# A change to a kernel

A Trainium2 kernel in raw Bass. Each change is traced through the code before it is run; then its result is given, and at the end why.

## The inputs

From the reference program:

~~~python
kernel_name = 'mk_early_fusion_d2_tok_img768_r4_163ef3'
~~~

The reference program's inputs, by name, type and shape:

~~~text
x: float32 [2, 32, 128, 128]
txt: float32 [2, 77, 192]
L0_tok_conv_w: float32 [128, 32, 8, 8]
L0_tok_conv_b: float32 [128]
L0_tok_ln1_g: float32 [2, 128]
L0_tok_ln1_b: float32 [2, 128]
L0_tok_qkv_w: float32 [2, 128, 1536]
L0_tok_out_w: float32 [2, 512, 128]
L0_tok_out_b: float32 [2, 128]
L0_tok_ln2_g: float32 [2, 128]
L0_tok_ln2_b: float32 [2, 128]
L0_tok_ff1_w: float32 [2, 128, 512]
L0_tok_ff1_b: float32 [2, 512]
L0_tok_ff2_w: float32 [2, 512, 128]
L0_tok_ff2_b: float32 [2, 128]
L0_tok_lnf_g: float32 [128]
L0_tok_lnf_b: float32 [128]
L0_tok_head_w: float32 [128, 192]
L0_tok_head_b: float32 [192]
L0_attn_W_qkv: float32 [576, 192]
L0_attn_b_qkv: float32 [576]
L0_ffn_ln1_g: float32 [192]
L0_ffn_ln1_b: float32 [192]
L0_ffn_qkv_w: float32 [576, 192]
L0_ffn_proj_w: float32 [192, 192]
L0_ffn_proj_b: float32 [192]
L0_ffn_ln2_g: float32 [192]
L0_ffn_ln2_b: float32 [192]
L0_ffn_gate_w: float32 [8, 192]
L0_ffn_gate_b: float32 [8]
L0_ffn_w1: float32 [8, 768, 192]
L0_ffn_b1: float32 [8, 768]
L0_ffn_w2: float32 [8, 192, 768]
L0_ffn_b2: float32 [8, 192]
L1_attn_Wq: float32 [192, 48]
L1_attn_Wkv: float32 [192, 384]
L1_attn_Wproj: float32 [192, 192]
L1_attn_bproj: float32 [192]
L1_ffn_v_w: float32 [192]
L1_ffn_v_b: float32 []
L1_ffn_gate_w: float32 [192, 8]
L1_ffn_gate_b: float32 [8]
L1_ffn_w1: float32 [8, 192, 768]
L1_ffn_b1: float32 [8, 768]
L1_ffn_w2: float32 [8, 768, 192]
L1_ffn_b2: float32 [8, 192]
L1_ffn_out_w: float32 [2, 192]
L1_ffn_out_b: float32 [192]
L1_ffn_bk_scale: float32 [192]
~~~

## The kernel

This version passes the check below. Parts that the changes do not touch are left out, as marked.

~~~python
import concourse.bass as bass
from concourse import mybir
from contextlib import ExitStack
F32 = mybir.dt.float32
F32R = mybir.dt.float32r
U32 = mybir.dt.uint32
ALU = mybir.AluOpType
ACT = mybir.ActivationFunctionType
AX = mybir.AxisListType
B = 2
TOK = 256
TXT = 77
N = TOK + TXT
NP = N + 1
COLS = B * NP
KP = 2048 // 128
D = 128
INNER = 512
DH = 64
LAYERS = 2
C = 192
CH = 96
ROWS = (128, 128, TXT)
NT = 3 * B
HEADS = 12
HD = 16
PAIRS = HEADS // 2
EXPERTS = 8
HID = 768
HC = HID // 128
EPS = 1e-5
G1 = 2
HG = 4
PROJ_BANKS = (2, 3, 0, 6, 7, 4)
LOGIT_BANKS = ((2, 7), (7, 7))
HD1 = C // (G1 * HG)
TURN_AT, PROJECT_AT, MIX_AT, GATE_AT = 5, 8, 17, 22
CL = 19
CN = 18
SL = CL * CN
CHAINS = 2 * B
ARENA = 35840
ALL, IMAGE = tuple(range(NT)), ((0, 1, 2), (3, 4, 5))
LN_TAGS = [(f"t{l}{name}_{b}", (2 * b, 2 * b + 1)) for l in range(LAYERS) for name in ("ln1", "ln2") for b in range(B)]
LN_TAGS += [(f"tlnf_{b}", (2 * b, 2 * b + 1)) for b in range(B)]
LN_TAGS += [("ret", ALL), ("ffn0", ALL), ("ln1", ALL), ("ln2_0", IMAGE[0]), ("ln2_1", IMAGE[1]),
            ("att1_0", IMAGE[0]), ("att1_1", IMAGE[1]), ("ffn1", ALL)]
LN_TILES = dict(LN_TAGS)
LN_ORDER = {tag: n for n, (tag, _) in enumerate(LN_TAGS)}
LN_BASE = {tag: sum(len(tiles) for _, tiles in LN_TAGS[:n]) for n, (tag, _) in enumerate(LN_TAGS)}
TURN = {tag: n for n, tag in enumerate(("ret", "proj", "att1"))}
X_TURN = {tag: n for n, tag in enumerate(("ln1", "ln2", "ffn1"))}
def fusion_kernel(nc, a, out):
    ctx = ExitStack()
    with ctx:
        def sb(name, shape, dt=F32):
            return ctx.enter_context(nc.sbuf_tensor(name, shape, dt))
        def sem(name):
            return ctx.enter_context(nc.semaphore(name))
        P = ctx.enter_context(nc.psum_tensor("P", [128, 8, 512], F32))
        ident = sb("ident", [128, 128])
# ... lines 62 to 66 left out
        rows = sb("rows", [128, 7, C])
# ... lines 68 to 76 left out
        gmask = sb("gmask", [CH, HG, HD1])
        outw_rows = sb("outw_rows", [B, 2, B, C])
        yn = sb("yn", [128, NT, C + 64])
        ynt = yn[:, 0:4, 0:D]
        h = sb("h", [128, NT, C])
        tT = sb("tT", [CH, 2, COLS])
        segmax = sb("segmax", [128, 4, 8])
# ... lines 84 to 100 left out
        wret = sb("wret", [CH, 2, 3 * C])
# ... lines 102 to 107 left out
        def place(name, parts, *shape, dt=F32, col=None):
            if col is not None:
                cursor[0] = col
            t = nc.alloc_sbuf_tensor_at(name, [parts, *shape], dt, offset=base + 4 * cursor[0])
            size = 1
            for n in shape:
                size *= n
            cursor[0] += (size + 7) // 8 * 8
            assert cursor[0] <= ARENA
            return t[(slice(None),) * (1 + len(shape))]
# ... lines 118 to 127 left out
        wff1 = place("wff1", 128, LAYERS, 512)
        wff2 = place("wff2", 128, LAYERS, 4, D)
        whead = place("whead", 128, C)
        xt = place("xt", 128, 4, D)
        yT = place("yT", 128, 512)
        qT = place("qT", 128, 4, 512)
        bd = place("bd", 128, B, 4, 128)
# ... lines 135 to 145 left out
        xf = place("xf", 128, 2, COLS)
        x_hi = place("x_hi", 128, 2, COLS, dt=F32R)
        x_lo = place("x_lo", 128, 2, COLS, dt=F32R)
        shared = cursor[0]
        qkT = place("qkT", CH, 4, COLS, col=0)
        sT = place("sT", 128, B * 3, N)
        vtok = place("vtok", 128, NT, C)
        decay = place("decay", 128, 3, N)
        wq_raw = place("wq_raw", 128, 2, 2 * PAIRS * 128)
        vaug = place("vaug", 128, NT, HEADS, 32, col=0)
# ... lines 156 to 161 left out
        wq_hi = place("wq_hi", 128, 2 * PAIRS * 128, dt=F32R, col=expert_col)
        wq_lo = place("wq_lo", 128, 2 * PAIRS * 128, dt=F32R)
        wq_b = place("wq_b", 128, 2 * PAIRS * 128, dt=F32R)
# ... lines 165 to 177 left out
        wva = place("wva", 128, 2, C, col=cursor[0] - HEADS * 128)
# ... lines 179 to 183 left out
        x2 = sums[:, :, 0, :]
# ... lines 185 to 201 left out
        S = {}
        def s(name):
            if name not in S:
                S[name] = sem(name)
            return S[name]
        block = ctx.enter_context(nc.Block())
        def col(i):
            return (i // 3) * NP + (i % 3) * 128
        def layernorm_stats(dve, tag, src):
            tiles = LN_TILES[tag]
            for t in tiles:
                nc.vector.bn_stats(stats[:, t, :], src[:, t, :]).then_inc(s("ln_stats"), 1)
            dve.wait_ge(s("ln_stats"), LN_BASE[tag] + len(tiles))
            for t in tiles:
                nc.vector.bn_aggr(mv[:, t, :], stats[:, t, :]).then_inc(s("ln_mean"), 1)
        def layernorm_apply(dve, tag, dst, src):
            tiles = LN_TILES[tag]
            dve.wait_ge(s("ln_mean"), LN_BASE[tag] + len(tiles))
            dve.wait_ge(s("ln_rstd"), LN_ORDER[tag] + 1)
            for t in tiles:
                if tag in ("ln1", "ln2_0", "ln2_1", "ffn1"):
                    nc.vector.tensor_scalar(dst[:, t, C:], src[:, t, 128:C], mv[:, t, 0:1], rstd[:, t:t + 1], ALU.subtract, ALU.mult)
                nc.vector.tensor_scalar(dst[:, t, 0:src.shape[-1]], src[:, t, :], mv[:, t, 0:1], rstd[:, t:t + 1],
                                        ALU.subtract, ALU.mult).then_inc(s("ln_norm"), 1)
        def layernorm(dve, tag, dst, src):
            layernorm_stats(dve, tag, src)
            layernorm_apply(dve, tag, dst, src)
        def prstd(pool, tag):
            tiles = LN_TILES[tag]
            t = slice(tiles[0], tiles[-1] + 1)
            pool.wait_ge(s("ln_mean"), LN_BASE[tag] + len(tiles))
            nc.gpsimd.tensor_scalar(varr[:, t], mv[:, t, 1], EPS, 0.0, ALU.add, ALU.add).then_inc(s("ln_var"), 1)
            pool.wait_ge(s("ln_var"), LN_ORDER[tag] + 1)
            nc.gpsimd.tensor_tensor(rstd[:, t], varr[:, t], neghalf[:, t], ALU.pow).then_inc(s("ln_rstd"), 1)
# ... lines 236 to 242 left out
        def ttranspose(pe, tag, images=range(B)):
            for b in images:
                for i in IMAGE[b]:
                    if tag == "ret":
                        pe.wait_ge(s("ln_norm"), LN_BASE[tag] + i + 1)
                    elif tag == "att1":
                        pe.wait_ge(s("ln_norm"), LN_BASE["att1_0"] + i + 1)
                    r = ROWS[i % 3]
                    for k in range(2):
                        last = nc.tensor.transpose(P[0:CH, turn_banks(tag, b) + k, (i % 3) * 128:(i % 3) * 128 + r],
                                                   yn[0:r, i, k * CH:(k + 1) * CH], ident[0:r, 0:r])
                last.then_inc(s("turned"), 1)
        def aevacuate(act, tag, images=range(B)):
            for b in images:
                act.wait_ge(s("turned"), B * TURN[tag] + b + 1)
                for k in range(2):
                    nc.scalar.activation(tT[:, k, b * NP:b * NP + N], P[0:CH, turn_banks(tag, b) + k, 0:N], ACT.Copy)\
                        .then_inc(s("turned_out"), 1)
        def turn_banks(tag, b):
            return 4 if (tag, b) == ("proj", 1) else 2 * b
        def stack_bank(u):
            return 2 * (u % 2) if u < PAIRS else 0
        def score_bank(w):
            return 4 + w % 4 if w < 6 * PAIRS else 2 + w % 2
        def xevacuate(act, tag, b, banks, cols):
            for k in range(2):
                src = P[:, banks + k, 0:N]
                for dst, sem_ in ((xf, "xf"), (x_hi, "x_hi")):
                    dst = dst[:, k, b * NP:b * NP + N]
                    if cols is None:
                        last = nc.scalar.activation(dst, src, ACT.Copy)
                    else:
                        last = nc.scalar.activation(dst, src, ACT.Identity, bias=mcols[:, cols + 2 + k:cols + 3 + k],
                                                    scale=mcols[:, cols + k:cols + k + 1])
                    last.then_inc(s(sem_), 1)
        def xlo(dve, tag, b):
            n = 2 * (B * X_TURN[tag] + b + 1)
            dve.wait_ge(s("xf"), n)
            dve.wait_ge(s("x_hi"), n)
            cols = slice(b * NP, (b + 1) * NP)
            nc.vector.tensor_tensor(x_lo[:, :, cols], xf[:, :, cols], x_hi[:, :, cols].bitcast(F32), ALU.subtract)\
                .then_inc(s("x_lo"), 1)
        def xturn(pe, tag, tiles, bank):
            for n, i in enumerate(tiles):
                pe.wait_ge(s("ln_norm"), LN_BASE[tag] + LN_TILES[tag].index(i) + 1)
                r = ROWS[i % 3]
                for k, src in enumerate((yn[0:r, i, 0:128], yn[0:r, i, 128:C + 64])):
                    last = nc.tensor.transpose(P[:, bank + k, n * 128:n * 128 + r], src, ident[0:r, 0:r])
            last.then_inc(s("x_turned"), 1)
# ... lines 292 to 294 left out
            def step(ins):
                count[0] += 1
                ins.then_inc(s("spec_step"), 1)
            def link(ins):
                step(ins)
                pool.wait_ge(s("spec_step"), count[0])
# ... lines 301 to 428 left out
        def weights_hi(act, moe, e, par, which=(0, 1, 2)):
            act.wait_ge(s(f"w_in{par}"), ((e // 2 if isinstance(e, int) else (e - par) // 2) + 1 + moe * (EXPERTS // 2)) * 64)
            pairs = ((w1a_hi[par][:, :], raw1[par][:, 0, :]), (w1b[par][:, :], raw1[par][:, 1, :]),
                     (w2_parts[par][:, :, 0, :], raw2[par][:, :, :]))
            for n in which:
                nc.scalar.activation(*pairs[n], ACT.Copy).then_inc(s("w_hi"), 1)
        def weights_lo(dve, moe, e, par, which=(0, 1, 2)):
            triples = ((w1a_lo[par][:, :], raw1[par][:, 0, :], w1a_hi[par][:, :]),
                       (w1b[par][64:128, :], raw1[par][64:128, 1, :], w1b[par][64:128, :]),
                       (w2_parts[par][:, :, 1, :], raw2[par][:, :, :], w2_parts[par][:, :, 0, :]))
            for n in which:
                dst, src, hi = triples[n]
                dve.wait_ge(s("w_hi"), 3 * (moe * EXPERTS + e) + n + 1)
                nc.vector.tensor_tensor(dst, src, hi.bitcast(F32), ALU.subtract).then_inc(s("w_lo"), 1)
# ... lines 443 to 707 left out
        def _(pool):
# ... lines 709 to 713 left out
            nc.gpsimd.memset(yn[:, :, :], 0.0).then_inc(s("yn_zeroed"), 1)
            nc.gpsimd.memset(lg[:, :, :], 0.0).then_inc(s("pads_zeroed"), 1)
            nc.gpsimd.memset(cw[:, :, :], 0.0).then_inc(s("pads_zeroed"), 1)
            pool.wait_ge(s("neghalf_set"), 1)
            for tag, _ in LN_TAGS:
                if tag.startswith("t"):
                    prstd(pool, tag)
                if tag == "t0ln1_1":
                    pool.wait_ge(s("consts_in"), 16 * 9)
                    nc.gpsimd.tensor_copy(selr[:, :, :], selw[:, :, :]).then_inc(s("selr_set"), 1)
                    pool.wait_ge(s("selr_set"), 1)
            prstd(pool, "ret")
            nc.gpsimd.memset(xf[:, :, :], 0.0).then_inc(s("xf_zeroed"), 1)
            pool.wait_ge(s("xf_zeroed"), 1)
            nc.gpsimd.tensor_copy(x_hi[:, :, :], xf[:, :, :]).then_inc(s("xf_zeroed"), 1)
            pool.wait_ge(s("qk_weights_in"), 16 * 6)
            pool.wait_ge(s("head"), 4)
            nc.gpsimd.tensor_copy(wq_hi, wq_raw[:, 0, :]).then_inc(s("wq_hi"), 1)
            nc.gpsimd.tensor_copy(wq_b, wq_raw[:, 1, :]).then_inc(s("wq_hi"), 1)
            pool.wait_ge(s("wq_hi"), 1)
            nc.gpsimd.tensor_tensor(wq_lo, wq_raw[:, 0, :], wq_hi.bitcast(F32), ALU.subtract).then_inc(s("wq_lo"), 1)
            pool.wait_ge(s("wq_hi"), 2)
            pool.wait_ge(s("wq_lo"), 1)
            nc.gpsimd.tensor_tensor(wq_b[64:128], wq_raw[64:128, 1, :], wq_b[64:128].bitcast(F32), ALU.subtract)\
                .then_inc(s("wq_lo"), 1)
            pool.wait_ge(s("wq_lo"), 2)
            prstd(pool, "ffn0")
            prstd(pool, "ln1")
            pool.wait_ge(s("ret_o"), NT)
            nc.gpsimd.memset(vaug, 0.0).then_inc(s("vaug_zeroed"), 1)
            pool.wait_ge(s("vaug_zeroed"), 1)
            nc.gpsimd.memset(vaug[:, :, :, HD:HD + 1], 1.0).then_inc(s("vaug_ones"), 1)
            nc.gpsimd.memset(sums[:, :, 1, :], 0.0).then_inc(s("sums_zeroed"), 1)
            for tag in ("ln2_0", "ln2_1", "att1_0", "att1_1", "ffn1"):
                prstd(pool, tag)
                if tag == "att1_1":
                    pool.wait_ge(s("mixed_in"), B)
                    nc.gpsimd.memset(sums[:, :, 1, :], 0.0).then_inc(s("sums_zeroed"), 1)
            nc.gpsimd.memset(sa[:, N:SL], 0.0).then_inc(s("sa_zeroed"), 1)
            spectral(pool)
        @block.scalar
        def _(act):
# ... lines 756 to 813 left out
                tok_y(2 * LAYERS, 4 * LAYERS, b)
            act.wait_ge(s("consts_in"), 16 * 9)
            act.wait_ge(s("pads_zeroed"), 4)
            aevacuate(act, "ret")
            for m in range(4):
                for b in range(B):
                    u = m * B + b
                    act.wait_ge(s("ret_qk"), u + 1)
                    nc.scalar.activation(qkT[:, m, b * NP:b * NP + N], P[0:CH, 4 + u % 4, 0:N], ACT.Identity,
                                         bias=chcols[:, m:m + 1]).then_inc(s("ret_qk_out"), 1)
            weights_hi(act, 0, 0, 0)
            act.wait_ge(s("xf_zeroed"), 2)
            for b in range(B):
                act.wait_ge(s("x_turned"), b + 1)
                xevacuate(act, "ln1", b, 2 * b, 0)
            def q_high(u):
                act.wait_ge(s("q_stack"), u + 1)
                nc.scalar.activation(qst[u // PAIRS][:, u % PAIRS, :], P[:, stack_bank(u), 0:NP], ACT.Identity,
                                     scale=signs[:, 0:1]).then_inc(s("q_hi"), 1)
            def k_high(u):
                act.wait_ge(s("k_stack"), u + 1)
                if u >= 2:
                    act.wait_ge(s("k_lo"), u - 1)
                nc.scalar.activation(khi[:, u % 2, :], P[:, stack_bank(u) + 1, 0:NP], ACT.Copy).then_inc(s("k_hi"), 1)
            def max_out(b):
                act.wait_ge(s("att_maxT"), b + 1)
                nc.scalar.activation(mxT[:, b, 0:N], P[0:HEADS, 7 if b == 0 else 0, 0:N], ACT.Copy).then_inc(s("att_max_out"), 1)
                nc.scalar.activation(mxT[:, b, N:NP], ident[0:HEADS, 127:128], ACT.Copy).then_inc(s("att_max_out"), 1)
            q_high(0)
            k_high(0)
            act.wait_ge(s("vaug_ones"), 1)
            for i in range(NT):
                act.wait_ge(s("att_v"), i + 1)
                r = ROWS[i % 3]
                nc.scalar.activation(vaug[0:r, i, :, 0:HD], P[0:r, 4 + i % 4, 0:C].rearrange("p (h d) -> p h d", d=HD), ACT.Copy)\
                    .then_inc(s("att_v_out"), 1)
            for u in range(1, PAIRS + 1):
                q_high(u)
                k_high(u)
            max_out(0)
            for b in range(B):
                if b == 1:
                    max_out(1)
# ... lines 857 to 909 left out
        def _(dve):
            count = [0]
            def step(ins):
                count[0] += 1
                ins.then_inc(s("dve_step"), 1)
            def settle():
                dve.wait_ge(s("dve_step"), count[0])
            def link(ins):
                step(ins)
                settle()
# ... lines 920 to 922 left out
            def tok_normalise(tag, b, row=None):
                layernorm(dve, f"{tag}_{b}", ynt, xt)
                if row is not None:
                    dve.wait_ge(s("ln_norm"), LN_BASE[f"{tag}_{b}"] + 2)
                    step(v.tensor_tensor(xt[:, 2 * b:2 * b + 2, :], xt[:, 2 * b:2 * b + 2, :],
                                         tokrows[:, row, :].unsqueeze(1).broadcast_to([128, 2, D]), ALU.add))
            def tok_add(name, l, b, bank):
                settle()
                dve.wait_ge(s(name), l * B + b + 1)
                link(v.tensor_tensor(xt[:, 2 * b:2 * b + 2, :], xt[:, 2 * b:2 * b + 2, :],
                                     P[:, bank, 0:2 * D].rearrange("p (t d) -> p t d", t=2), ALU.add))
            def tok_maxima(l, b):
                n = l * B + b
# ... lines 936 to 959 left out
            def tok_context(l, b):
# ... lines 961 to 970 left out
                v.tensor_tensor(w2[:, b, :, :], P[:, 4 * b + 1, :].rearrange("p (q d) -> p q d", q=4),
                                ksum[:, :, b].unsqueeze(2).broadcast_to([128, 4, D]), ALU.mult).then_inc(s("tok_w2_out"), 1)
            for b in range(B):
                dve.wait_ge(s("conv"), b + 1)
                link(v.tensor_tensor(xt[:, 2 * b:2 * b + 2, :], P[:, 4 * b:4 * b + 2, 0:D],
                                     tokrows[:, 0, :].unsqueeze(1).broadcast_to([128, 2, D]), ALU.add))
                tok_normalise("t0ln1", b, 1)
            for l in range(LAYERS):
# ... lines 979 to 991 left out
                        tok_normalise("tlnf", b)
            dve.wait_ge(s("h_zeroed"), 1)
            dve.wait_ge(s("consts_in"), 16 * 9)
            for i in range(4):
                dve.wait_ge(s("head"), i + 1)
                link(v.tensor_tensor(h[:, (i // 2) * 3 + i % 2, :], P[:, 4 * (i // 2) + i % 2, 0:C], rows[:, 0, :], ALU.add))
            dve.wait_ge(s("txt_in"), 32)
            layernorm(dve, "ret", yn, h)
            for i in range(NT):
                dve.wait_ge(s("ret_v"), i + 1)
                r = ROWS[i % 3]
                v.tensor_tensor(vtok[0:r, i, :], P[0:r, i % 4, 0:C], rows[0:r, 1, :], ALU.add).then_inc(s("ret_v_out"), 1)
            dve.wait_ge(s("decay_in"), 16)
            for b in range(B):
                for j in range(3):
                    u = b * 3 + j
                    r = ROWS[j]
                    dve.wait_ge(s("ret_scores"), u + 1)
                    v.tensor_tensor(sT[0:r, u, j * 128:N], P[0:r, 4 + u % 4, j * 128:N], decay[0:r, j, j * 128:N], ALU.mult)\
                        .then_inc(s("ret_scores_out"), 1)
            for i in range(NT):
                dve.wait_ge(s("ret_o"), i + 1)
                r = ROWS[i % 3]
                v.tensor_tensor(h[0:r, i, :], h[0:r, i, :], P[0:r, i % 4, 0:C], ALU.add).then_inc(s("ret_o_out"), 1)
            dve.wait_ge(s("ret_o_out"), NT)
            layernorm(dve, "ffn0", x2, h)
            weights_lo(dve, 0, 0, 0)
            dve.wait_ge(s("ln_norm"), LN_BASE["ffn0"] + NT)
            dve.wait_ge(s("turned"), B * TURN["ret"] + B)
            layernorm(dve, "ln1", yn, x2)
            for b in range(B):
                xlo(dve, "ln1", b)
            dve.wait_ge(s("ln_norm"), LN_BASE["ln1"] + NT)
            v.tensor_tensor(x2[:, :, :], x2[:, :, :], rows[:, 2, :].unsqueeze(1).broadcast_to([128, NT, C]), ALU.add)\
                .then_inc(s("proj_bias"), 1)
            def low(u):
                dve.wait_ge(s("q_hi"), u + 1)
                dst, bank = qst[u // PAIRS], stack_bank(u)
                for z in range(2):
                    r = slice(32 + 64 * z, 64 + 64 * z)
                    v.scalar_tensor_tensor(dst[r, u % PAIRS, :], P[r, bank, 0:NP], signs[r, 0:1], dst[r, u % PAIRS, :].bitcast(F32),
                                           ALU.mult, ALU.subtract).then_inc(s("q_lo"), 1)
                dve.wait_ge(s("k_hi"), u + 1)
                v.scalar_tensor_tensor(kst[u // PAIRS][:, u % PAIRS, :], P[:, bank + 1, 0:NP], signs[:, 1:2],
                                       khi[:, u % 2, :].bitcast(F32), ALU.mult, ALU.subtract).then_inc(s("k_lo"), 1)
            def maxima(u, tiles):
                for t in tiles:
                    w, r, head = 6 * u + t, ROWS[t % 3], 2 * (u % PAIRS) + t // 3
                    dve.wait_ge(s("att_scores"), w + 1)
                    v.tensor_reduce(mx[0:r, u // PAIRS, t % 3, head:head + 1], P[0:r, score_bank(w), 0:N], AX.X, ALU.max)\
                        .then_inc(s("att_max"), 1)
            def normalise(grp):
                b, g = grp // 3, grp % 3
                dve.wait_ge(s("att_o_turned"), grp * 3 + 3)
                o = [P[0:ROWS[i], 7, i * 128:(i + 1) * 128].rearrange("p (h e) -> p h e", e=32) for i in range(3)]
                for i in range(3):
                    v.reciprocal(rden[0:ROWS[i], i, :], o[i][:, :, HD]).then_inc(s("att_inverse"), 1)
                for i in range(3):
                    r = ROWS[i]
                    dve.wait_ge(s("att_inverse"), grp * 3 + i + 1)
                    v.tensor_tensor(yn[0:r, b * 3 + i, g * 64:(g + 1) * 64].rearrange("p (h e) -> p h e", e=HD), o[i][:, :, 0:HD],
                                    rden[0:r, i, :].unsqueeze(2).broadcast_to([r, 4, HD]), ALU.mult).then_inc(s("att_o"), 1)
            def add_projected(b):
                for i in IMAGE[b]:
                    dve.wait_ge(s("att_proj"), i + 1)
                    r = ROWS[i % 3]
                    v.tensor_tensor(x2[0:r, i, :], x2[0:r, i, :], P[0:r, PROJ_BANKS[i], 0:C], ALU.add)\
                        .then_inc(s("att_proj_out"), 1)
            low(0)
            for u in range(2 * PAIRS):
                maxima(u, range(4))
                if u + 1 < 2 * PAIRS:
                    low(u + 1)
                maxima(u, (4, 5))
                if u in (PAIRS + 2, PAIRS + 4):
                    normalise((u - PAIRS) // 2 - 1)
            normalise(2)
            dve.wait_ge(s("proj_bias"), 1)
            add_projected(0)
            dve.wait_ge(s("att_proj_out"), 3)
            layernorm_stats(dve, "ln2_0", x2)
# ... lines 1073 to 1167 left out
        def _(pe):
# ... lines 1169 to 1179 left out
            def tok_turn(tag, b):
                for i in range(2):
                    pe.wait_ge(s("ln_norm"), LN_BASE[f"{tag}_{b}"] + i + 1)
                    last = nc.tensor.transpose(P[:, 4 * b + 3, i * 128:(i + 1) * 128], ynt[:, 2 * b + i, :], ident[:, :])
                last.then_inc(s("tok_turned"), 1)
            def tok_tile(b, i):
                return slice((2 * b + i) * 128, (2 * b + i + 1) * 128)
# ... lines 1187 to 1272 left out
            for b in range(B):
                tok_turn("tlnf", b)
                pe.wait_ge(s("tok_y"), 2 * LAYERS * B + b + 1)
                for i in range(2):
                    mm(P[:, 4 * b + i, 0:C], yT[:, tok_tile(b, i)], whead[:, :], start=True, stop=True).then_inc(s("head"), 1)
            pe.wait_ge(s("consts_in"), 16 * 9)
            pe.wait_ge(s("weights_in"), 16 * 2)
            ttranspose(pe, "ret")
            pe.wait_ge(s("turned_out"), 2 * B * TURN["ret"] + 2 * B)
            for i in range(NT):
                r = ROWS[i % 3]
                if i >= 4:
                    pe.wait_ge(s("ret_v_out"), i - 3)
                for k in range(2):
                    last = mm(P[0:r, i % 4, 0:C], tT[:, k, col(i):col(i) + r], wret[:, k, 2 * C:3 * C], start=(k == 0), stop=(k == 1))
                last.then_inc(s("ret_v"), 1)
            for m in range(4):
                for b in range(B):
                    u = m * B + b
                    if u >= 4:
                        pe.wait_ge(s("ret_qk_out"), u - 3)
                    for k in range(2):
                        last = mm(P[0:CH, 4 + u % 4, 0:N], wret[:, k, m * CH:(m + 1) * CH], tT[:, k, b * NP:b * NP + N],
                                  start=(k == 0), stop=(k == 1))
                    last.then_inc(s("ret_qk"), 1)
            pe.wait_ge(s("ret_qk_out"), 8)
            for b in range(B):
                for j in range(3):
                    u = b * 3 + j
                    r = ROWS[j]
                    if u >= 4:
                        pe.wait_ge(s("ret_scores_out"), u - 3)
                    for k in range(2):
                        last = mm(P[0:r, 4 + u % 4, j * 128:N], qkT[:, 2 + k, b * NP + j * 128:b * NP + j * 128 + r],
                                  qkT[:, k, b * NP + j * 128:b * NP + N], start=(k == 0), stop=(k == 1))
                    last.then_inc(s("ret_scores"), 1)
            pe.wait_ge(s("ret_scores_out"), NT)
            pe.wait_ge(s("ret_v_out"), NT)
            for b in range(B):
                for i in range(3):
                    if b * 3 + i >= 4:
                        pe.wait_ge(s("ret_o_out"), b * 3 + i - 3)
                    r = ROWS[i]
                    for j in range(i + 1):
                        last = mm(P[0:r, (b * 3 + i) % 4, 0:C], sT[0:ROWS[j], b * 3 + j, i * 128:i * 128 + r],
                                  vtok[0:ROWS[j], b * 3 + j, :], start=(j == 0), stop=(j == i))
                    last.then_inc(s("ret_o"), 1)
            pe.wait_ge(s("attention_weights_in"), 16 * 5)
            for b in range(B):
                xturn(pe, "ln1", IMAGE[b], 2 * b)
            def stack(u, m):
                before = u - 2 if u < PAIRS else PAIRS - 2 if u == PAIRS else u - 1
                if before >= 0:
                    pe.wait_ge(s("k_lo" if m else "q_lo"), before + 1 if m else 2 * (before + 1))
                f = slice((m * PAIRS + u % PAIRS) * 128, (m * PAIRS + u % PAIRS + 1) * 128)
                cols = slice((u // PAIRS) * NP, (u // PAIRS + 1) * NP)
                for n, (w, x_, k) in enumerate(((wq_hi, x_hi, 0), (wq_hi, x_lo, 0), (wq_lo, x_hi, 0), (wq_b, x_hi, 1), (wq_b, x_lo, 1))):
                    last = mm(P[:, stack_bank(u) + m, 0:NP], w[:, f], x_[:, k, cols], start=(n == 0), stop=(n == 4))
                last.then_inc(s("k_stack" if m else "q_stack"), 1)
            def score(u, t):
                w, i = 6 * u + t, t % 3
                if t == 0:
                    pe.wait_ge(s("q_lo"), 2 * (u + 1))
                    pe.wait_ge(s("k_lo"), u + 1)
                if w < 6 * PAIRS:
                    if w >= 4:
                        pe.wait_ge(s("att_max"), w - 3)
                elif w >= 6 * PAIRS + 2:
                    pe.wait_ge(s("att_max"), w - 1)
                part, b, p = slice(64 * (t // 3), 64 * (t // 3) + 64), u // PAIRS, u % PAIRS
                mm(P[0:ROWS[i], score_bank(w), 0:NP], qst[b][part, p, i * 128:i * 128 + ROWS[i]], kst[b][part, p, :],
                   start=True, stop=True).then_inc(s("att_scores"), 1)
            def turn_maxima(b):
                pe.wait_ge(s("att_max"), (b + 1) * 6 * PAIRS)
                for i in range(3):
                    r = ROWS[i]
# ... lines 1349 to 1367 left out
            def turn_outputs(grp):
# ... lines 1369 to 1373 left out
                for i in range(3):
                    nc.tensor.transpose(P[0:ROWS[i], 7, i * 128:(i + 1) * 128], ao[:, grp % 3, i * 128:i * 128 + ROWS[i]],
                                        ident[:, :]).then_inc(s("att_o_turned"), 1)
            def project(b):
                pe.wait_ge(s("turned_out"), 2 * B * TURN["proj"] + 2 * (b + 1))
                for i in IMAGE[b]:
                    r = ROWS[i % 3]
                    for k in range(2):
                        last = mm(P[0:r, PROJ_BANKS[i], 0:C], tT[:, k, col(i):col(i) + r], wpa[:, k, :], start=(k == 0), stop=(k == 1))
                    last.then_inc(s("att_proj"), 1)
            pe.wait_ge(s("x_lo"), B)
            pe.wait_ge(s("wq_lo"), 2)
            for u in range(2):
                for m in range(2):
                    stack(u, m)
            for i in range(NT):
                r = ROWS[i % 3]
                if i >= 4:
                    pe.wait_ge(s("att_v_out"), i - 3)
                for p, k in ((slice(0, 128), 0), (slice(0, 64), 1)):
                    last = mm(P[0:r, 4 + i % 4, 0:C], xf[p, k, col(i):col(i) + r], wva[p, k, :], start=(k == 0), stop=(k == 1))
                last.then_inc(s("att_v"), 1)
            pe.wait_ge(s("att_v_out"), NT)
            pe.wait_ge(s("selr_set"), 1)
            for u in range(PAIRS):
                if 0 < u < PAIRS - 1:
                    for m in range(2):
                        stack(u + 1, m)
                for t in range(6):
                    score(u, t)
                if u == PAIRS - 1:
                    for m in range(2):
                        stack(PAIRS, m)
            turn_maxima(0)
            for u in range(2 * 3 * HEADS):
                b, t = u // (3 * HEADS), u % (3 * HEADS)
                if t == 0:
# ... lines 1411 to 1505 left out
def kernel(**inputs):
# ... lines 1507 to 1511 left out
    T = np.transpose
# ... lines 1513 to 1524 left out
    decay = np.where(diff >= 0, np.float64(f(0.99)) ** np.maximum(diff, 0), 0.0) / np.sqrt(float(C))
# ... lines 1526 to 1563 left out
    aps = {k[3:]: nc.dram_tensor(k, v.shape, mybir.dt.from_np(v.dtype), kind="ExternalInput").ap() for k, v in arrays.items()}
    out = nc.dram_tensor("out_0", (B, N, C), F32, kind="ExternalOutput").ap()
# ... lines 1566 to 1568 left out
~~~

## The check

Each version is built for the chip and then run in the instruction-level simulator with its race detector on. The run must end, and the outputs must be finite and agree with the reference within bounds. A version can fail by a data race, a semaphore race, a deadlock, NaN or inf, wrong values, a read of memory that it has not written, or a refusal by the build. The simulator fills memory that was never written with NaN and refuses most reads of bytes that still belong to an earlier tile.

## Change 1, to the kernel above

~~~diff
--- before.py
+++ after.py
@@ -43,7 +43,8 @@
 ALL, IMAGE = tuple(range(NT)), ((0, 1, 2), (3, 4, 5))
 LN_TAGS = [(f"t{l}{name}_{b}", (2 * b, 2 * b + 1)) for l in range(LAYERS) for name in ("ln1", "ln2") for b in range(B)]
 LN_TAGS += [(f"tlnf_{b}", (2 * b, 2 * b + 1)) for b in range(B)]
-LN_TAGS += [("ret", ALL), ("ffn0", ALL), ("ln1", ALL), ("ln2_0", IMAGE[0]), ("ln2_1", IMAGE[1]),
+LN_TAGS += [("ret_0", IMAGE[0]), ("ret_1", IMAGE[1]), ("ffn0_0", IMAGE[0]), ("ln1_0", IMAGE[0]), ("ffn0_1", IMAGE[1]),
+            ("ln1_1", IMAGE[1]), ("ln2_0", IMAGE[0]), ("ln2_1", IMAGE[1]),
             ("att1_0", IMAGE[0]), ("att1_1", IMAGE[1]), ("ffn1", ALL)]
 LN_TILES = dict(LN_TAGS)
 LN_ORDER = {tag: n for n, (tag, _) in enumerate(LN_TAGS)}
@@ -219,7 +220,7 @@
             dve.wait_ge(s("ln_mean"), LN_BASE[tag] + len(tiles))
             dve.wait_ge(s("ln_rstd"), LN_ORDER[tag] + 1)
             for t in tiles:
-                if tag in ("ln1", "ln2_0", "ln2_1", "ffn1"):
+                if tag in ("ln1_0", "ln1_1", "ln2_0", "ln2_1", "ffn1"):
                     nc.vector.tensor_scalar(dst[:, t, C:], src[:, t, 128:C], mv[:, t, 0:1], rstd[:, t:t + 1], ALU.subtract, ALU.mult)
                 nc.vector.tensor_scalar(dst[:, t, 0:src.shape[-1]], src[:, t, :], mv[:, t, 0:1], rstd[:, t:t + 1],
                                         ALU.subtract, ALU.mult).then_inc(s("ln_norm"), 1)
@@ -244,7 +245,7 @@
             for b in images:
                 for i in IMAGE[b]:
                     if tag == "ret":
-                        pe.wait_ge(s("ln_norm"), LN_BASE[tag] + i + 1)
+                        pe.wait_ge(s("ln_norm"), LN_BASE["ret_0"] + i + 1)
                     elif tag == "att1":
                         pe.wait_ge(s("ln_norm"), LN_BASE["att1_0"] + i + 1)
                     r = ROWS[i % 3]
@@ -259,11 +260,11 @@
                     nc.scalar.activation(tT[:, k, b * NP:b * NP + N], P[0:CH, turn_banks(tag, b) + k, 0:N], ACT.Copy)\
                         .then_inc(s("turned_out"), 1)
         def turn_banks(tag, b):
-            return 4 if (tag, b) == ("proj", 1) else 2 * b
+            return 0 if tag == "ret" else 4 if (tag, b) == ("proj", 1) else 2 * b
         def stack_bank(u):
             return 2 * (u % 2) if u < PAIRS else 0
         def score_bank(w):
-            return 4 + w % 4 if w < 6 * PAIRS else 2 + w % 2
+            return (4 if w < 6 * PAIRS else 2) + w % 2
         def xevacuate(act, tag, b, banks, cols):
             for k in range(2):
                 src = P[:, banks + k, 0:N]
@@ -722,23 +723,12 @@
                     pool.wait_ge(s("consts_in"), 16 * 9)
                     nc.gpsimd.tensor_copy(selr[:, :, :], selw[:, :, :]).then_inc(s("selr_set"), 1)
                     pool.wait_ge(s("selr_set"), 1)
-            prstd(pool, "ret")
-            nc.gpsimd.memset(xf[:, :, :], 0.0).then_inc(s("xf_zeroed"), 1)
+            nc.gpsimd.memset(xf[:, :, N::NP], 0.0).then_inc(s("xf_zeroed"), 1)
             pool.wait_ge(s("xf_zeroed"), 1)
-            nc.gpsimd.tensor_copy(x_hi[:, :, :], xf[:, :, :]).then_inc(s("xf_zeroed"), 1)
-            pool.wait_ge(s("qk_weights_in"), 16 * 6)
-            pool.wait_ge(s("head"), 4)
-            nc.gpsimd.tensor_copy(wq_hi, wq_raw[:, 0, :]).then_inc(s("wq_hi"), 1)
-            nc.gpsimd.tensor_copy(wq_b, wq_raw[:, 1, :]).then_inc(s("wq_hi"), 1)
-            pool.wait_ge(s("wq_hi"), 1)
-            nc.gpsimd.tensor_tensor(wq_lo, wq_raw[:, 0, :], wq_hi.bitcast(F32), ALU.subtract).then_inc(s("wq_lo"), 1)
-            pool.wait_ge(s("wq_hi"), 2)
-            pool.wait_ge(s("wq_lo"), 1)
-            nc.gpsimd.tensor_tensor(wq_b[64:128], wq_raw[64:128, 1, :], wq_b[64:128].bitcast(F32), ALU.subtract)\
-                .then_inc(s("wq_lo"), 1)
-            pool.wait_ge(s("wq_lo"), 2)
-            prstd(pool, "ffn0")
-            prstd(pool, "ln1")
+            nc.gpsimd.tensor_copy(x_hi[:, :, N::NP], xf[:, :, N::NP]).then_inc(s("xf_zeroed"), 1)
+            pool.wait_ge(s("xf_zeroed"), 2)
+            for tag in ("ret_0", "ret_1", "ffn0_0", "ln1_0", "ffn0_1", "ln1_1"):
+                prstd(pool, tag)
             pool.wait_ge(s("ret_o"), NT)
             nc.gpsimd.memset(vaug, 0.0).then_inc(s("vaug_zeroed"), 1)
             pool.wait_ge(s("vaug_zeroed"), 1)
@@ -814,18 +804,21 @@
                 tok_y(2 * LAYERS, 4 * LAYERS, b)
             act.wait_ge(s("consts_in"), 16 * 9)
             act.wait_ge(s("pads_zeroed"), 4)
-            aevacuate(act, "ret")
-            for m in range(4):
-                for b in range(B):
-                    u = m * B + b
+            aevacuate(act, "ret", (0,))
+            for b in range(B):
+                for m in range(4):
+                    u = 4 * b + m
                     act.wait_ge(s("ret_qk"), u + 1)
-                    nc.scalar.activation(qkT[:, m, b * NP:b * NP + N], P[0:CH, 4 + u % 4, 0:N], ACT.Identity,
+                    nc.scalar.activation(qkT[:, m, b * NP:b * NP + N], P[0:CH, 4 + u % 2, 0:N], ACT.Identity,
                                          bias=chcols[:, m:m + 1]).then_inc(s("ret_qk_out"), 1)
-            weights_hi(act, 0, 0, 0)
+                if b == 0:
+                    aevacuate(act, "ret", (1,))
+                    act.wait_ge(s("qk_weights_in"), 16 * 6)
+                    nc.scalar.activation(wq_hi, wq_raw[:, 0, :], ACT.Copy).then_inc(s("wq_hi"), 1)
+                    nc.scalar.activation(wq_b, wq_raw[:, 1, :], ACT.Copy).then_inc(s("wq_hi"), 1)
             act.wait_ge(s("xf_zeroed"), 2)
-            for b in range(B):
-                act.wait_ge(s("x_turned"), b + 1)
-                xevacuate(act, "ln1", b, 2 * b, 0)
+            act.wait_ge(s("x_turned"), 1)
+            xevacuate(act, "ln1", 0, 0, 0)
             def q_high(u):
                 act.wait_ge(s("q_stack"), u + 1)
                 nc.scalar.activation(qst[u // PAIRS][:, u % PAIRS, :], P[:, stack_bank(u), 0:NP], ACT.Identity,
@@ -841,15 +834,20 @@
                 nc.scalar.activation(mxT[:, b, N:NP], ident[0:HEADS, 127:128], ACT.Copy).then_inc(s("att_max_out"), 1)
             q_high(0)
             k_high(0)
-            act.wait_ge(s("vaug_ones"), 1)
-            for i in range(NT):
-                act.wait_ge(s("att_v"), i + 1)
-                r = ROWS[i % 3]
-                nc.scalar.activation(vaug[0:r, i, :, 0:HD], P[0:r, 4 + i % 4, 0:C].rearrange("p (h d) -> p h d", d=HD), ACT.Copy)\
-                    .then_inc(s("att_v_out"), 1)
             for u in range(1, PAIRS + 1):
                 q_high(u)
                 k_high(u)
+                if u == 2:
+                    act.wait_ge(s("x_turned"), 2)
+                    xevacuate(act, "ln1", 1, 6, 0)
+                if 3 <= u <= 5:
+                    act.wait_ge(s("vaug_ones"), 1)
+                    for i in (2 * u - 6, 2 * u - 5):
+                        act.wait_ge(s("att_v"), i + 1)
+                        r = ROWS[i % 3]
+                        nc.scalar.activation(vaug[0:r, i, :, 0:HD], P[0:r, 6 + i % 2, 0:C].rearrange("p (h d) -> p h d", d=HD), ACT.Copy)\
+                            .then_inc(s("att_v_out"), 1)
+                    weights_hi(act, 0, 0, 0, (u - 3,))
             max_out(0)
             for b in range(B):
                 if b == 1:
@@ -992,38 +990,48 @@
                         tok_normalise("tlnf", b)
             dve.wait_ge(s("h_zeroed"), 1)
             dve.wait_ge(s("consts_in"), 16 * 9)
-            for i in range(4):
-                dve.wait_ge(s("head"), i + 1)
-                link(v.tensor_tensor(h[:, (i // 2) * 3 + i % 2, :], P[:, 4 * (i // 2) + i % 2, 0:C], rows[:, 0, :], ALU.add))
             dve.wait_ge(s("txt_in"), 32)
-            layernorm(dve, "ret", yn, h)
-            for i in range(NT):
-                dve.wait_ge(s("ret_v"), i + 1)
-                r = ROWS[i % 3]
-                v.tensor_tensor(vtok[0:r, i, :], P[0:r, i % 4, 0:C], rows[0:r, 1, :], ALU.add).then_inc(s("ret_v_out"), 1)
-            dve.wait_ge(s("decay_in"), 16)
-            for b in range(B):
+            for b in range(B):
+                for i in range(2):
+                    dve.wait_ge(s("head"), 2 * b + i + 1)
+                    v.tensor_tensor(h[:, 3 * b + i, :], P[:, 4 * b + i, 0:C], rows[:, 0, :], ALU.add).then_inc(s("head_out"), 1)
+                dve.wait_ge(s("head_out"), 2 * (b + 1))
+                layernorm(dve, f"ret_{b}", yn, h)
+            def ret_values(b):
+                for i in IMAGE[b]:
+                    dve.wait_ge(s("ret_v"), i + 1)
+                    r = ROWS[i % 3]
+                    v.tensor_tensor(vtok[0:r, i, :], P[0:r, 2 + i % 3 % 2, 0:C], rows[0:r, 1, :], ALU.add).then_inc(s("ret_vo_out"), 1)
+            def ret_decayed(b):
+                dve.wait_ge(s("decay_in"), 16)
                 for j in range(3):
-                    u = b * 3 + j
-                    r = ROWS[j]
+                    u, r = b * 3 + j, ROWS[j]
                     dve.wait_ge(s("ret_scores"), u + 1)
-                    v.tensor_tensor(sT[0:r, u, j * 128:N], P[0:r, 4 + u % 4, j * 128:N], decay[0:r, j, j * 128:N], ALU.mult)\
+                    v.tensor_tensor(sT[0:r, u, j * 128:N], P[0:r, 6 + u % 2, j * 128:N], decay[0:r, j, j * 128:N], ALU.mult)\
                         .then_inc(s("ret_scores_out"), 1)
-            for i in range(NT):
-                dve.wait_ge(s("ret_o"), i + 1)
-                r = ROWS[i % 3]
-                v.tensor_tensor(h[0:r, i, :], h[0:r, i, :], P[0:r, i % 4, 0:C], ALU.add).then_inc(s("ret_o_out"), 1)
-            dve.wait_ge(s("ret_o_out"), NT)
-            layernorm(dve, "ffn0", x2, h)
-            weights_lo(dve, 0, 0, 0)
-            dve.wait_ge(s("ln_norm"), LN_BASE["ffn0"] + NT)
+            def ret_added(b):
+                for i in IMAGE[b]:
+                    dve.wait_ge(s("ret_o"), i + 1)
+                    r = ROWS[i % 3]
+                    v.tensor_tensor(h[0:r, i, :], h[0:r, i, :], P[0:r, 2 + (i % 3 + 1) % 2, 0:C], ALU.add).then_inc(s("ret_vo_out"), 1)
+                dve.wait_ge(s("ret_vo_out"), 6 * (b + 1))
+            ret_values(0)
+            dve.wait_ge(s("wq_hi"), 2)
+            v.tensor_tensor(wq_b[64:128], wq_raw[64:128, 1, :], wq_b[64:128].bitcast(F32), ALU.subtract).then_inc(s("wq_lo"), 1)
+            ret_decayed(0)
+            ret_added(0)
+            layernorm_stats(dve, "ffn0_0", h)
+            ret_values(1)
+            layernorm_apply(dve, "ffn0_0", x2, h)
+            dve.wait_ge(s("ln_norm"), LN_BASE["ffn0_0"] + 3)
+            layernorm_stats(dve, "ln1_0", x2)
+            v.tensor_tensor(wq_lo, wq_raw[:, 0, :], wq_hi.bitcast(F32), ALU.subtract).then_inc(s("wq_lo"), 1)
+            ret_decayed(1)
             dve.wait_ge(s("turned"), B * TURN["ret"] + B)
-            layernorm(dve, "ln1", yn, x2)
-            for b in range(B):
-                xlo(dve, "ln1", b)
-            dve.wait_ge(s("ln_norm"), LN_BASE["ln1"] + NT)
-            v.tensor_tensor(x2[:, :, :], x2[:, :, :], rows[:, 2, :].unsqueeze(1).broadcast_to([128, NT, C]), ALU.add)\
-                .then_inc(s("proj_bias"), 1)
+            layernorm_apply(dve, "ln1_0", yn, x2)
+            ret_added(1)
+            xlo(dve, "ln1", 0)
+            layernorm_stats(dve, "ffn0_1", h)
             def low(u):
                 dve.wait_ge(s("q_hi"), u + 1)
                 dst, bank = qst[u // PAIRS], stack_bank(u)
@@ -1058,14 +1066,25 @@
                     v.tensor_tensor(x2[0:r, i, :], x2[0:r, i, :], P[0:r, PROJ_BANKS[i], 0:C], ALU.add)\
                         .then_inc(s("att_proj_out"), 1)
             low(0)
+            layernorm_apply(dve, "ffn0_1", x2, h)
+            dve.wait_ge(s("ln_norm"), LN_BASE["ffn0_1"] + 3)
+            layernorm_stats(dve, "ln1_1", x2)
             for u in range(2 * PAIRS):
                 maxima(u, range(4))
                 if u + 1 < 2 * PAIRS:
                     low(u + 1)
+                if u == 0:
+                    layernorm_apply(dve, "ln1_1", yn, x2)
                 maxima(u, (4, 5))
+                if u == 1:
+                    dve.wait_ge(s("ln_norm"), LN_BASE["ln1_1"] + 3)
+                    v.tensor_tensor(x2[:, :, :], x2[:, :, :], rows[:, 2, :].unsqueeze(1).broadcast_to([128, NT, C]), ALU.add)\
+                        .then_inc(s("proj_bias"), 1)
+                    xlo(dve, "ln1", 1)
                 if u in (PAIRS + 2, PAIRS + 4):
                     normalise((u - PAIRS) // 2 - 1)
             normalise(2)
+            weights_lo(dve, 0, 0, 0)
             dve.wait_ge(s("proj_bias"), 1)
             add_projected(0)
             dve.wait_ge(s("att_proj_out"), 3)
@@ -1277,49 +1296,58 @@
                     mm(P[:, 4 * b + i, 0:C], yT[:, tok_tile(b, i)], whead[:, :], start=True, stop=True).then_inc(s("head"), 1)
             pe.wait_ge(s("consts_in"), 16 * 9)
             pe.wait_ge(s("weights_in"), 16 * 2)
-            ttranspose(pe, "ret")
-            pe.wait_ge(s("turned_out"), 2 * B * TURN["ret"] + 2 * B)
-            for i in range(NT):
-                r = ROWS[i % 3]
-                if i >= 4:
-                    pe.wait_ge(s("ret_v_out"), i - 3)
-                for k in range(2):
-                    last = mm(P[0:r, i % 4, 0:C], tT[:, k, col(i):col(i) + r], wret[:, k, 2 * C:3 * C], start=(k == 0), stop=(k == 1))
-                last.then_inc(s("ret_v"), 1)
-            for m in range(4):
-                for b in range(B):
-                    u = m * B + b
-                    if u >= 4:
-                        pe.wait_ge(s("ret_qk_out"), u - 3)
+            def ret_turned(b):
+                ttranspose(pe, "ret", (b,))
+            def ret_values(b):
+                pe.wait_ge(s("turned_out"), 2 * (b + 1))
+                for i in IMAGE[b]:
+                    r, n = ROWS[i % 3], 6 * b + i % 3
+                    if n >= 2:
+                        pe.wait_ge(s("ret_vo_out"), n - 1)
                     for k in range(2):
-                        last = mm(P[0:CH, 4 + u % 4, 0:N], wret[:, k, m * CH:(m + 1) * CH], tT[:, k, b * NP:b * NP + N],
+                        last = mm(P[0:r, 2 + n % 2, 0:C], tT[:, k, col(i):col(i) + r], wret[:, k, 2 * C:3 * C], start=(k == 0), stop=(k == 1))
+                    last.then_inc(s("ret_v"), 1)
+            def ret_queries_keys(b):
+                for m in range(4):
+                    u = 4 * b + m
+                    if u >= 2:
+                        pe.wait_ge(s("ret_qk_out"), u - 1)
+                    for k in range(2):
+                        last = mm(P[0:CH, 4 + u % 2, 0:N], wret[:, k, m * CH:(m + 1) * CH], tT[:, k, b * NP:b * NP + N],
                                   start=(k == 0), stop=(k == 1))
                     last.then_inc(s("ret_qk"), 1)
-            pe.wait_ge(s("ret_qk_out"), 8)
-            for b in range(B):
+            def ret_scores(b):
+                pe.wait_ge(s("ret_qk_out"), 4 * (b + 1))
                 for j in range(3):
-                    u = b * 3 + j
-                    r = ROWS[j]
-                    if u >= 4:
-                        pe.wait_ge(s("ret_scores_out"), u - 3)
+                    u, r = b * 3 + j, ROWS[j]
+                    if u >= 2:
+                        pe.wait_ge(s("ret_scores_out"), u - 1)
                     for k in range(2):
-                        last = mm(P[0:r, 4 + u % 4, j * 128:N], qkT[:, 2 + k, b * NP + j * 128:b * NP + j * 128 + r],
+                        last = mm(P[0:r, 6 + u % 2, j * 128:N], qkT[:, 2 + k, b * NP + j * 128:b * NP + j * 128 + r],
                                   qkT[:, k, b * NP + j * 128:b * NP + N], start=(k == 0), stop=(k == 1))
                     last.then_inc(s("ret_scores"), 1)
-            pe.wait_ge(s("ret_scores_out"), NT)
-            pe.wait_ge(s("ret_v_out"), NT)
-            for b in range(B):
+            def ret_outputs(b):
                 for i in range(3):
-                    if b * 3 + i >= 4:
-                        pe.wait_ge(s("ret_o_out"), b * 3 + i - 3)
-                    r = ROWS[i]
+                    r, n = ROWS[i], 6 * b + 3 + i
+                    pe.wait_ge(s("ret_vo_out"), max(n - 1, 6 * b + 3))
+                    pe.wait_ge(s("ret_scores_out"), 3 * b + i + 1)
                     for j in range(i + 1):
-                        last = mm(P[0:r, (b * 3 + i) % 4, 0:C], sT[0:ROWS[j], b * 3 + j, i * 128:i * 128 + r],
+                        last = mm(P[0:r, 2 + n % 2, 0:C], sT[0:ROWS[j], b * 3 + j, i * 128:i * 128 + r],
                                   vtok[0:ROWS[j], b * 3 + j, :], start=(j == 0), stop=(j == i))
                     last.then_inc(s("ret_o"), 1)
+            ret_turned(0)
+            ret_values(0)
+            pe.wait_ge(s("head_out"), 4)
+            ret_queries_keys(0)
+            ret_turned(1)
+            ret_scores(0)
+            ret_outputs(0)
+            ret_values(1)
+            ret_queries_keys(1)
+            ret_scores(1)
             pe.wait_ge(s("attention_weights_in"), 16 * 5)
-            for b in range(B):
-                xturn(pe, "ln1", IMAGE[b], 2 * b)
+            ret_outputs(1)
+            xturn(pe, "ln1_0", IMAGE[0], 0)
             def stack(u, m):
                 before = u - 2 if u < PAIRS else PAIRS - 2 if u == PAIRS else u - 1
                 if before >= 0:
@@ -1334,10 +1362,7 @@
                 if t == 0:
                     pe.wait_ge(s("q_lo"), 2 * (u + 1))
                     pe.wait_ge(s("k_lo"), u + 1)
-                if w < 6 * PAIRS:
-                    if w >= 4:
-                        pe.wait_ge(s("att_max"), w - 3)
-                elif w >= 6 * PAIRS + 2:
+                if w % (6 * PAIRS) >= 2:
                     pe.wait_ge(s("att_max"), w - 1)
                 part, b, p = slice(64 * (t // 3), 64 * (t // 3) + 64), u // PAIRS, u % PAIRS
                 mm(P[0:ROWS[i], score_bank(w), 0:NP], qst[b][part, p, i * 128:i * 128 + ROWS[i]], kst[b][part, p, :],
@@ -1381,29 +1406,37 @@
                     for k in range(2):
                         last = mm(P[0:r, PROJ_BANKS[i], 0:C], tT[:, k, col(i):col(i) + r], wpa[:, k, :], start=(k == 0), stop=(k == 1))
                     last.then_inc(s("att_proj"), 1)
-            pe.wait_ge(s("x_lo"), B)
+            def att_values(tiles):
+                for i in tiles:
+                    r = ROWS[i % 3]
+                    if i >= 2:
+                        pe.wait_ge(s("att_v_out"), i - 1)
+                    for p, k in ((slice(0, 128), 0), (slice(0, 64), 1)):
+                        last = mm(P[0:r, 6 + i % 2, 0:C], xf[p, k, col(i):col(i) + r], wva[p, k, :], start=(k == 0), stop=(k == 1))
+                    last.then_inc(s("att_v"), 1)
+            pe.wait_ge(s("x_lo"), 1)
             pe.wait_ge(s("wq_lo"), 2)
+            pe.wait_ge(s("ret_vo_out"), 2 * NT)
             for u in range(2):
                 for m in range(2):
                     stack(u, m)
-            for i in range(NT):
-                r = ROWS[i % 3]
-                if i >= 4:
-                    pe.wait_ge(s("att_v_out"), i - 3)
-                for p, k in ((slice(0, 128), 0), (slice(0, 64), 1)):
-                    last = mm(P[0:r, 4 + i % 4, 0:C], xf[p, k, col(i):col(i) + r], wva[p, k, :], start=(k == 0), stop=(k == 1))
-                last.then_inc(s("att_v"), 1)
-            pe.wait_ge(s("att_v_out"), NT)
-            pe.wait_ge(s("selr_set"), 1)
             for u in range(PAIRS):
                 if 0 < u < PAIRS - 1:
                     for m in range(2):
                         stack(u + 1, m)
                 for t in range(6):
                     score(u, t)
+                if u == 1:
+                    xturn(pe, "ln1_1", IMAGE[1], 6)
+                if u == 2:
+                    pe.wait_ge(s("x_lo"), 2)
+                if 2 <= u <= 4:
+                    att_values((2 * u - 4, 2 * u - 3))
                 if u == PAIRS - 1:
                     for m in range(2):
                         stack(PAIRS, m)
+            pe.wait_ge(s("att_v_out"), NT)
+            pe.wait_ge(s("selr_set"), 1)
             turn_maxima(0)
             for u in range(2 * 3 * HEADS):
                 b, t = u // (3 * HEADS), u % (3 * HEADS)
~~~

### Trace

1. Hunks in order.
- LN_TAGS: "ret", "ffn0", "ln1" split per image; the LN_BASE and LN_ORDER values move.
- layernorm_apply: tag tuple gains ln1_0 and ln1_1.
- ttranspose: base tag becomes ret_0.
- turn_banks: "ret" is 0 for both images. score_bank: 4/5, then 2/3.
- Pool: xf and x_hi memsets shrink to pad columns and move ahead of the retention rstds; the waits `qk_weights_in` and `head` go, as does the wq split.
- ACT: ret evacuation per image, qkT from banks 4/5, wq_hi and wq_b copies, xevacuate(1) from bank 6, vaug and weights_hi inside the u loop.
- DVE: head adds and ret norm per image (`head_out`); `ret_vo_out` replaces two semaphores; wq_lo here; ln work threaded into the maxima loop.
- PE: retention per image on banks 0-7, xturn split, score waits, att_values on banks 6/7.

2. LN counts. Sizes after the token tags: ret_0 3, ret_1 3, ffn0_0 3, ln1_0 3, ffn0_1 3, ln1_1 3, ln2_0 3, and so on. DVE applies in the order ret_0, ret_1, ffn0_0, ln1_0, ffn0_1, ln1_1, and the stats run in the same order. Pool's loop has the same order. ttranspose with i=3 waits for LN_BASE["ret_0"]+4, the first tile of ret_1. The counts agree.

3. Head and ret_0, on tile numbers. DVE at b=0: `dve.wait_ge(s("head"), 2 * b + i + 1)` waits for 1, then 2. It adds h tiles 0 and 1, waits `head_out` 2, and runs `layernorm(dve, f"ret_{b}", yn, h)` over IMAGE[0] = (0, 1, 2). That writes yn[:, 0..2, 0:192].
Who else uses yn then? `ynt = yn[:, 0:4, 0:D]` is the token layernorm output. PE runs `for b in range(B): tok_turn("tlnf", b)`, then waits for tok_y and issues the head matmuls. tok_turn reads `ynt[:, 2 * b + i, :]`: tiles 0 and 1 at b=0, tiles 2 and 3 at b=1.
PE order is: transpose tiles 0, 1; head 1, 2; transpose tiles 2, 3; head 3, 4. So head=2 rises before the transpose of tile 2 is issued.

4. Is the DVE write of yn tile 2 held back by something else? The waits before it are h_zeroed, consts_in, txt_in, head 2, head_out 2, ln_stats, ln_mean and ln_rstd. Of these head comes from PE, with value 2, which covers only tiles 0 and 1.
ln_rstd comes from Pool. Pool reaches prstd("ret_0") after the token tags, the xf pad memset and the x_hi copy, whose waits are on xf_zeroed from Pool itself. prstd waits ln_mean (DVE) and ln_var (Pool). Removed `pool.wait_ge(s("head"), 4)` is nowhere before it, and in the old code the DVE waited for head 4 before any ret statistic.
The token rstds wait on DVE statistics, which tlnf_1 finishes before PE turns it. No `tok_turned` wait for tlnf_1 is printed on this path. The omitted DVE lines 979 to 991 lie before these waits, and `tok_normalise("tlnf", b)` comes right after them. The turn of tlnf_1 sits after head 2 in PE's stream. A DVE wait on that turn's count just before the write would order it, but no printed line needs one: DVE's next need is head. The omitted lines are not counted on.
So DVE writes yn[:, 2, 0:192] while PE's transpose reads yn[:, 2, 0:128] with nothing ordering them. The Trainium skill's architecture page says engines run in parallel and synchronise only through semaphores. This is an unordered read and write of SBUF. Usually the transpose is quicker, so values may come out right, but a detector that follows semaphores sees no order.

5. Tiles 0 and 1 are clean: their transposes precede head 1 in PE's stream and TensorE matmuls complete in program order. Tile 3 is written by ret_1 after head 4, so it is closed. Only tile 2 is open.

6. PSUM in retention. ret_turned(0) writes banks 0/1 after ln_norm of ret_0, which follows the DVE reads of banks 0/1. Banks 4/5 hold head b=1, and `pe.wait_ge(s("head_out"), 4)` closes them before ret_queries_keys(0). ret_turned(1) follows turned_out 2, so banks 0/1 are free. Banks 2/3: ret_values n=0,1,2 goes to 2,3,2, and DVE reads 2+i%3%2, the same. Outputs n=3,4,5 go to 3,2,3, and DVE reads 2+(i%3+1)%2 = 3,2,3. The wait n-1 frees the bank each time; for b=1, n=6 waits for 5, so output n=4 is out of bank 2.
Scores: u=2 on bank 6 waits for scores_out 1; u=5 on bank 7 waits for 4. Queries and keys: u=7 waits for 6, freeing bank 5.

7. wq split. ACT writes wq_hi after ret_qk 4, which follows head 4 on PE, and after qk_weights_in. DVE waits wq_hi 2 before both subtractions, and PE waits wq_lo 2. vaug at column 0 has 2304 columns against 2672 of qkT; Pool's ret_o 6 puts it after the scores that read qkT.
xf's pad memset now precedes the head matmuls. Whether xf shares columns with token buffers depends on placements at 135-145, which are left out.

8. Attention. Score w=2 waits for att_max 1, freeing bank 4; w=36 starts on bank 2 after k_lo 7, so the last stack on 2/3 has been read. Could ACT and PE stall each other? PE u=1: stack(2), scores, xturn(ln1_1). DVE applies ln1_1 after low(1) in u=0, from stack(1), already issued. ACT evacuates at u=2 after k_high(2). DVE does xlo at u=1 after low(2). PE then takes x_lo 2 after score(2). att_values(0,1) meets ACT at u=3, after stack(3). No cycle appears. weights_hi is issued once in three parts, and weights_lo follows.

9. Weighing: counts, banks and waiting order hold where printed. The one fault is step 4, present on every build since no semaphore joins the two sides, and met early, before retention proper. The forecast is a data race on yn tile 2 between DVE's ret_0 normalisation and PE's tlnf_1 transpose.

Verdict before the run: it fails with a data race (chance of passing: 10 in 100).

### Result

The version failed with a data race.

~~~text
RaceCondition: Single-core race (core 0)
WRITE(yn) without proper synchronization with prior op READ(yn) which is PE instruction #309, but this WRITE is only synchronized with PE instructions through #308.
Prior Instruction I-4512 :  PE Matmult wait:S[ln_norm]>=19 out=[dt.float32@P_set+3584:[[4096, 128], [1, 128]]] in=[dt.float32@ident_set:[[128, 128], [1, 128]], dt.float32@yn_set+512:[[1536, 128], [1, 128]]] start_tensor_calc=True stop_tensor_calc=True is_transpose=True tile_size=(128, 128) tile_position=(0, 0) 
Current Instruction I-2314 : DVE TensorScalarPtr out=[dt.float32@yn_set+512:[[1536, 128], [1, 192]]] in=[dt.float32@h_set+384:[[1152, 128], [1, 192]], dt.float32@mv_set+4:[[12, 128], [1, 1]], dt.float32@rstd_set+2:[[6, 128], [1, 1]]] op0=AluOpType.subtract reverse0=False op1=AluOpType.mult reverse1=False apply_transpose=False is_tensor_scalar_addr=False is_scalar_tensor_tensor=False is_tensor_tensor_scan=False negate_second_output=False  update:S[ln_norm]++1
~~~

## Trying a fix

Step 4 found this race. PE instruction #309, waiting for `ln_norm` 19, reads `yn` at 512, tile 2, for `tlnf_1`; DVE's `ret_0` write there is ordered only through #308. `head` 3 follows that transpose, so DVE must wait for it before applying.

~~~diff
--- before.py
+++ after.py
@@ -997,5 +997,7 @@
                     v.tensor_tensor(h[:, 3 * b + i, :], P[:, 4 * b + i, 0:C], rows[:, 0, :], ALU.add).then_inc(s("head_out"), 1)
                 dve.wait_ge(s("head_out"), 2 * (b + 1))
-                layernorm(dve, f"ret_{b}", yn, h)
+                layernorm_stats(dve, f"ret_{b}", h)
+                dve.wait_ge(s("head"), 3)
+                layernorm_apply(dve, f"ret_{b}", yn, h)
             def ret_values(b):
                 for i in IMAGE[b]:
~~~

`head` 3 is posted by a matmul that PE issues after both `tlnf_1` transposes, so tile 2 is read before the write. At `b` = 1 the wait is already met. That matmul needs no retention result, so no deadlock arises, and no count moves. The main risk is a second fault hidden so far: `x2` or the pad columns of `xf` may share left-out placements with buffers still in use. Chance of passing: 76 in 100.

The patched version passed the check.

The pass confirms that `head` 3 orders the tile 2 read before the write; the patched version was not run on a chip. The patch cures the fault and leaves the per-image split and the early statistics in place. It gives up any overlap of `ret_0`'s normalisation with the `tlnf_1` transposes and the work up to `head` 3. Tiles 0 and 1 are held too, though only tile 2 needs it; a wait just before that tile's write would be narrower.

## Why change 1 failed

The rule is from the Trainium skill's overview: engines run in parallel, and semaphores alone order them. Before the change, `dve.wait_ge(s("head"), i + 1)` ran up to 4 ahead of the whole ret norm, and heads 3 and 4 follow both transposes of the second image.

A chip would be exposed too: nothing in the failing version stops DVE from overwriting tile 2 before PE has read it. The failing version was not run on a chip, so wrong output there was not seen.

The trace in hindsight. The forecast was right, for the real cause. Steps 3 and 4 decided it.

Step 7 is false in "xf's pad memset now precedes the head matmuls": the memset moved ahead of the ret rstd, whose `ln_mean` wait had put it after head 4, so the two are now unordered and it may run before, beside or after them. Step 1's "xf and x_hi memsets" is false for x_hi, which is filled by `tensor_copy`. Step 3's "head=2 rises before the transpose of tile 2 is issued" is too strong: PE does not wait for its own `head` count, so it may issue that transpose before the count rises. The race needs only that `head` 2 can rise before the transpose has read tile 2.

The result settles step 4's doubt over the left-out DVE lines: they do not order this pair. Step 7's overlap question rests on left-out placements; the patched version keeps those memset lines and passed, which settles nothing about the chip.

To carry over. When a stage is split per image and its wait drops from the whole count to a partial one, check by tile index which earlier reads of the reused buffer, here the other image's transposes, only the full count had covered.
